# A change to a kernel

A Trainium2 kernel in raw Bass. Each change is traced through the code before it is run; then its result is given, and at the end why.

## The inputs

From the reference program:

~~~python
kernel_name = 'mk_gnn_ffn_d1_gnn_r8_d18d3a'
~~~

The reference program's inputs, by name, type and shape:

~~~text
x: float32 [12500, 256]
src: int32 [200000]
dst: int32 [200000]
edge_weight: float32 [200000]
L0_gnn_c1_w1: float32 [256, 256]
L0_gnn_c1_b1: float32 [256]
L0_gnn_c1_w2: float32 [256, 256]
L0_gnn_c1_b2: float32 [256]
L0_gnn_c1_g: float32 [256]
L0_gnn_c1_b: float32 [256]
L0_gnn_bn1_g: float32 [256]
L0_gnn_bn1_b: float32 [256]
L0_gnn_c2_w1: float32 [256, 256]
L0_gnn_c2_b1: float32 [256]
L0_gnn_c2_w2: float32 [256, 256]
L0_gnn_c2_b2: float32 [256]
L0_gnn_c2_g: float32 [256]
L0_gnn_c2_b: float32 [256]
L0_gnn_bn2_g: float32 [256]
L0_gnn_bn2_b: float32 [256]
L0_ffn_gamma: float32 [256]
L0_ffn_beta: float32 [256]
L0_ffn_Wr: float32 [256, 8]
L0_ffn_br: float32 [8]
L0_ffn_W1: float32 [8, 256, 512]
L0_ffn_b1: float32 [8, 512]
L0_ffn_W2: float32 [8, 512, 256]
L0_ffn_b2: float32 [8, 256]
~~~

## The kernel

This version passes the check below. Parts that the changes do not touch are left out, as marked.

~~~python
from contextlib import ExitStack, contextmanager
import concourse.bass as bass
from concourse import mybir
ALU = mybir.AluOpType
ACT = mybir.ActivationFunctionType
F32 = mybir.dt.float32
F32R = mybir.dt.float32r
BF16 = mybir.dt.bfloat16
I32 = mybir.dt.int32
U32 = mybir.dt.uint32
P = 128
EPS = 1e-5
NODES = 12500
C = 256
CG = C // P
NODE_TILES = -(-NODES // P)
NODES_PAD = NODE_TILES * P
# ... lines 18 to 22 left out
RING = 16
HALF = RING // 2
SUM_BANKS = 4
# ... lines 26 to 31 left out
BY_ROW = (70, 86)
TURN_RING = 17
TURN_BANKS = 3
TURN_CHECK = 5
# ... lines 36 to 43 left out
CHUNKS = NODES // COLS
REST = NODES - CHUNKS * COLS
GROUP = 7
GROUPS = NODE_TILES // GROUP
assert GROUPS * GROUP == NODE_TILES and GROUPS % 2 == 0
EXPERTS = 8
# ... lines 50 to 55 left out
TABLE_ROWS = TABLE_TILES * P
OUT_ROWS = NODES_PAD + P
def gate(eng, sem, value, passed):
    eng.wait_ge(sem, value)
    eng.sem_inc(passed, 1)
@contextmanager
def phase(nc, name):
# ... lines 63 to 66 left out
    with ExitStack() as ctx:
        yield (lambda n, shape, dt: ctx.enter_context(nc.sbuf_tensor(f"{name}_{n}", shape, dt)),
               lambda n, shape, dt: ctx.enter_context(nc.psum_tensor(f"{name}_{n}", shape, dt)),
# ... lines 70 to 72 left out
def plan_tiles(nc, d, t):
    with phase(nc, "pt") as (sb, ps, sem, ctx):
        K = STEP_CHUNKS
# ... lines 76 to 83 left out
        turned = ps("turned", [P, 4, 512], F32)
        s_iota = sem("iota")
        s_chain = sem("chain")
        s_exceeding = sem("exceeding")
        s_wide = sem("wide")
# ... lines 89 to 92 left out
        s_turned = sem("turned")
        s_out = sem("out")
        s_ident = sem("ident")
        s_pad = sem("pad")
        s_mask = sem("mask")
        s_table = sem("table")
        s_columns = sem("columns")
# ... lines 100 to 140 left out
            def link(ins):
                n[0] += 1
                ins.then_inc(s_chain, 1)
                dve.wait_ge(s_chain, n[0])
# ... lines 145 to 167 left out
            pe.matmul(wide_tiles[:, 0:1], t["ones"][:], exceeding[:], start=True, stop=True).then_inc(s_wide, 1)
# ... lines 169 to 182 left out
def plan_steps(nc, d, t):
    with phase(nc, "pl") as (sb, ps, sem, ctx):
        K = STEP_CHUNKS
# ... lines 186 to 189 left out
        entry = sb("entry", [P, K], F32)
# ... lines 191 to 204 left out
        count = ps("count", [P, 512], F32)
        turned = ps("turned", [P, 4, 512], F32)
        s_in = sem("in")
        s_iota = sem("iota")
        s_chain = sem("chain")
        s_entered = sem("entered")
        s_count = sem("count")
        s_tile = sem("tile")
        s_node = sem("node")
# ... lines 214 to 217 left out
        s_turned = sem("turned")
# ... lines 219 to 247 left out
            def link(ins):
                n[0] += 1
                ins.then_inc(s_chain, 1)
                dve.wait_ge(s_chain, n[0])
# ... lines 252 to 303 left out
        G = GROUP
        x = sb("x", [P, 2, G, C], F32)
        stats = sb("stats", [P, G, 6], F32)
        moments = sb("moments", [P, G, 2], F32)
# ... lines 308 to 313 left out
        minus_half = sb("minus_half", [P, G], F32)
        turned = ps("turned", [P, 3, 512], F32)
        product = ps("product", [P, 4, 512], F32)
        s_w = sem("s_w")
        s_x = [sem("s_x0"), sem("s_x1")]
        s_stat = sem("s_stat")
        s_aggr = sem("s_aggr")
        s_var = sem("s_var")
        s_rstd = sem("s_rstd")
        s_kept = sem("s_kept")
        s_xn = sem("s_xn")
        s_turned = sem("s_turned")
# ... lines 326 to 331 left out
        passed = sem("passed")
        x_view = d["x"].rearrange("(n p) c -> p n c", p=P)
# ... lines 334 to 360 left out
                dve.tensor_copy(t["node_stats"][:, bass.ds(g * (2 * G), 2 * G)],
                                moments[:].rearrange("p g s -> p (g s)")).then_inc(s_kept, 1)
# ... lines 363 to 391 left out
                pool.memset(t["sums"][:, :, tile * P:(tile + tiles) * P], 0.0)
# ... lines 393 to 441 left out
            def store(g, u):
                act.wait_ge(s_h, (g + 3) * G)
                act.dma_start(h_view[:, bass.ds(g * G, G), :], h[:, u, :, :]).then_inc(s_stored[u], 16)
# ... lines 445 to 474 left out
        passed = sem("passed")
        sums = t["sums"]
# ... lines 477 to 532 left out
def sum_by_turns(nc, d, t, source, name):
    with phase(nc, name) as (sb, ps, sem, ctx):
# ... lines 535 to 546 left out
        s_column = [sem(f"s_column{b}") for b in range(len(BY_ROW))]
# ... lines 548 to 551 left out
        passed = sem("passed")
        sums = t["sums"]
# ... lines 554 to 609 left out
        def _(pe):
            pe.sem_inc(s_multiplied, TURN)
            with pe.Fori(0, TURNS) as i:
                for p in range(TURN):
# ... lines 614 to 624 left out
                    for g in range(CG):
                        last = pe.matmul(partial[:, p % TURN_BANKS, g * P:(g + 1) * P],
# ... lines 627 to 651 left out
def normalize_sums(nc, d, t, layer):
    with phase(nc, layer + "_ns") as (sb, ps, sem, ctx):
        U = 2
        sums = t["sums"]
# ... lines 656 to 663 left out
        stats = sb("stats", [P, CG, CHUNKS + 1, 6], F32)
        moments = sb("moments", [P, CG, 2], F32)
        scale = sb("scale", [P, CG], F32)
# ... lines 667 to 669 left out
        s_w = sem("s_w")
# ... lines 671 to 677 left out
        s_var = sem("s_var")
        s_rstd = sem("s_rstd")
        s_chain = sem("s_chain")
        s_first = sem("s_first")
        s_relu = sem("s_relu")
        passed = sem("passed")
# ... lines 684 to 711 left out
        def _(pe):
            pe.wait_ge(s_w_low, 1)
            pe.sem_inc(s_z, U)
            def product_of(chunk, u, col, cols):
# ... lines 716 to 718 left out
                for co in range(CG):
                    for k in range(CG):
                        for n, (w_part, part) in enumerate(parts):
                            last = pe.matmul(z[:, u * CG + co, 0:cols], w_part[:, k, co * P:(co + 1) * P],
                                             part[:, u, k, 0:cols], start=(k == 0 and n == 0),
                                             stop=(k == CG - 1 and n == 2))
                last.then_inc(s_z, 1)
            over_chunks(pe, product_of)
        @block.scalar
        def _(act):
            act.preload_act_table(ACT.Relu)
            act.sem_inc(s_biased, U * CG)
            act.wait_ge(s_w, 96)
            act.activation(w2_high[:], w2[:], ACT.Copy).then_inc(s_w_high, 1)
            def split_high(chunk, u, col, cols):
                gate(act, s_z, chunk + 1, passed)
                act.activation(high[:, u, :, 0:cols], sums[:, :, bass.ds(col, cols)], ACT.Copy).then_inc(s_high, 1)
            def add_bias(chunk, u, col, cols):
                gate(act, s_z, U + chunk + 1, passed)
                for co in range(CG):
                    act.activation(sums[:, co, bass.ds(col, cols)], z[:, u * CG + co, 0:cols], ACT.Identity,
                                   bias=b2[:, co:co + 1]).then_inc(s_biased, 1)
            def first_norm(chunk, u, col, cols):
                for co in range(CG):
                    v = sums[:, co, bass.ds(col, cols)]
                    act.activation(v, v, ACT.Relu, bias=shift[:, co:co + 1],
                                   scale=scale[:, co:co + 1]).then_inc(s_relu, 1)
# ... lines 746 to 749 left out
        def _(pool):
            for n in range(2):
                pool.wait_ge(s_var, n + 1)
                for co in range(CG):
                    pool.tensor_tensor(moments[:, co, 1:2], moments[:, co, 1:2], t["minus_half"][:],
                                       ALU.pow).then_inc(s_rstd, 1)
        @block.vector
        def _(dve):
            n = [0]
            def link(ins):
                n[0] += 1
                ins.then_inc(s_chain, 1)
                dve.wait_ge(s_chain, n[0])
            def statistics(ready, counted_from):
                def of_chunk(chunk, u, col, cols):
                    for co in range(CG):
                        gate(dve, ready, chunk * CG + (counted_from + co + 1), passed)
                        dve.bn_stats(stats[:, co, bass.ds(chunk, 1), :].rearrange("p a s -> p (a s)"),
                                     sums[:, co, bass.ds(col, cols)]).then_inc(s_stats, 1)
                return of_chunk
            def coefficients(which, to_scale, to_shift):
                dve.wait_ge(s_stats, (which + 1) * CG * (CHUNKS + 1))
                for co in range(CG):
                    link(dve.bn_aggr(moments[:, co, :], stats[:, co, :, :].rearrange("p a s -> p (a s)")))
                dve.tensor_scalar(moments[:, :, 1], moments[:, :, 1], EPS, None, ALU.add).then_inc(s_var, 1)
                dve.wait_ge(s_rstd, (which + 1) * CG)
# ... lines 776 to 778 left out
            def split_low(chunk, u, col, cols):
                dve.wait_ge(s_high, chunk + 1)
                dve.tensor_tensor(low[:, u, :, 0:cols], sums[:, :, bass.ds(col, cols)],
                                  high[:, u, :, 0:cols].bitcast(F32), ALU.subtract).then_inc(s_low, 1)
            dve.wait_ge(s_w, 96)
            dve.wait_ge(s_w_high, 1)
            dve.tensor_tensor(w2_low[:], w2[:], w2_high[:].bitcast(F32), ALU.subtract).then_inc(s_w_low, 1)
            over_chunks_lagging(dve, split_low, statistics(s_biased, U * CG))
            coefficients(0, scale[:], shift[:]).then_inc(s_first, 1)
            over_chunks(dve, statistics(s_relu, 0))
            coefficients(1, t["bn_scale"][:], t["bn_shift"][:])
def project_hidden(nc, d, t):
    with phase(nc, "ph") as (sb, ps, sem, ctx):
# ... lines 792 to 799 left out
        s_w = sem("s_w")
# ... lines 801 to 805 left out
        passed = sem("passed")
# ... lines 807 to 815 left out
        def _(sp):
            sp.dma_start(w1[:], d["c2_w1"].rearrange("(k p) c -> p k c", p=P)).then_inc(s_w, 16)
            sp.dma_start(b1[:], d["c2_b1"].partition_broadcast(P)).then_inc(s_w, 16)
            for u in range(U):
                sp.sem_inc(s_stored[u], 16)
            def store(i, chunk, u, tiles):
                sp.wait_ge(s_h, (chunk + 1) * TILES if tiles == TILES else CHUNKS * TILES + LAST)
                sp.dma_start(h_view[:, bass.ds(chunk * TILES, tiles), :], h[:, u, 0:tiles, :]
                             ).then_inc(s_stored[u], 16)
            over_chunks(sp, store)
            sp.wait_ge(s_stored[0], 16 * (CHUNKS // U + 2))
            sp.wait_ge(s_stored[1], 16 * (CHUNKS // U + 1))
            sp.wait_ge(s_w, 32)
        @block.scalar
        def _(act):
            act.preload_act_table(ACT.Relu)
            def norm(i, chunk, u, tiles):
                gate(act, s_product, (chunk + 1) * TILES, passed)
                for k in range(CG):
                    act.activation(a[:, u, k, 0:tiles * P], t["sums"][:, k, bass.ds(chunk * COLS, tiles * P)],
                                   ACT.Relu, bias=t["bn_shift"][:, k:k + 1],
                                   scale=t["bn_scale"][:, k:k + 1]).then_inc(s_a, 1)
            over_chunks(act, norm)
        @block.tensor
        def _(pe):
            pe.wait_ge(s_w, 32)
            pe.sem_inc(s_product, U * TILES)
            def multiply(i, chunk, u, tiles):
                for j in range(tiles):
# ... lines 845 to 848 left out
                    for k in range(CG):
                        last = pe.matmul(product[:, j, 0:C], a[:, u, k, j * P:(j + 1) * P], w1[:, k, :],
                                         start=(k == 0), stop=(k == CG - 1))
                    last.then_inc(s_product, 1)
            over_chunks(pe, multiply)
        @block.vector
        def _(dve):
            dve.wait_ge(s_w, 32)
            dve.sem_inc(s_biased, TILES)
            def bias(i, chunk, u, tiles):
                for j in range(tiles):
                    n = chunk * TILES + j
                    dve.wait_ge(s_product, U * TILES + n + 1)
                    if j == 0:
                        dve.wait_ge(s_stored[u], i * 16 + 16)
                    dve.tensor_tensor(biased[:, u, j, :], product[:, j, 0:C], b1[:], ALU.add).then_inc(s_biased, 1)
                dve.wait_ge(s_a, (chunk + 1) * CG)
                dve.tensor_scalar(t["sums"][:, :, bass.ds(chunk * COLS, tiles * P)],
                                  t["zeros"][:, 0:1].unsqueeze(1).to_broadcast([P, CG, tiles * P]), 0.0, None, ALU.add)
            over_chunks(dve, bias)
        @block.gpsimd
        def _(pool):
            def relu(i, chunk, u, tiles):
                for j in range(tiles):
                    gate(pool, s_biased, TILES + chunk * TILES + j + 1, passed)
                    if j == 0:
                        gate(pool, s_stored[u], i * 16 + 16, passed)
                    pool.tensor_scalar(h[:, u, j, :], biased[:, u, j, :], 0.0, None, ALU.max).then_inc(s_h, 1)
# ... lines 877 to 896 stand in the diff
        which = sb("which", [P, G, E], U32)
        which_f = sb("which_f", [P, G, E], F32)
        experts_i = sb("experts_i", [P, G, E], I32)
        experts = sb("experts", [P, G, E], F32)
        slots_of = sb("slots_of", [P, G, E], F32)
        chosen = sb("chosen", [P, 2, G, E], F32)
        both = sb("both", [P, G, E], F32)
        of_group = sb("of_group", [P, E], F32)
        carried = sb("carried", [P, E], F32)
# ... lines 906 to 918 stand in the diff
        ps_c = ps("ps_c", [P, 512], F32)
# ... lines 920 to 942 stand in the diff
        s_ratio = sem("s_ratio")
# ... lines 944 to 1055 stand in the diff
                    pe.matmul(ps_c[:, j * E:G * E], t["ones"][:],
                              both[:, 0:G - j, :].rearrange("p g e -> p (g e)"), start=False, stop=False)
# ... lines 1058 to 1085 stand in the diff
            pool.iota(token_i[:], [[P, G]], base=-GROUP * P, channel_multiplier=1).then_inc(s_const, 1)
# ... lines 1087 to 1238 stand in the diff
        counts_ps = ps("counts_ps", [P, 512], F32)
        counts = sb("counts", [P, E], I32)
        tiles_i = sb("tiles_i", [P, E], I32)
        tiles = sb("tiles", [P, E], F32)
        base = sb("base", [P, E], F32)
        tile_i = sb("tile_i", [P, L], I32)
        tile_no = sb("tile_no", [P, L], F32)
        within = sb("within", [P, L], F32)
        entered = sb("entered", [P, L], F32)
        expert = sb("expert", [P, L], F32)
        first = sb("first", [P, L], F32)
        s_counts = sem("s_counts")
        s_iota = sem("s_iota")
        s_chain = sem("s_chain")
        block = ctx.enter_context(nc.Block())
        @block.sync
        def _(sp):
            biases, *weights = t["ffn_loaded"]
            sp.dma_start(t["ffn_b1"][:], d["b1"].rearrange("e h -> (e h)").partition_broadcast(P)).then_inc(biases, 16)
            sp.dma_start(t["ffn_b2"][:], d["b2"].rearrange("e c -> (e c)").partition_broadcast(P)).then_inc(biases, 16)
            for e in range(E):
# ... lines 1260 to 1264 left out
        def _(pe):
            pe.matmul(counts_ps[:, 0:E], t["ones"][:], t["chosen_by"][:], start=True, stop=True).then_inc(s_counts, 1)
# ... lines 1267 to 1270 left out
        def _(dve):
            n = [0]
            def link(ins):
                n[0] += 1
                ins.then_inc(s_chain, 1)
                dve.wait_ge(s_chain, n[0])
            dve.wait_ge(s_counts, 1)
            link(dve.tensor_scalar(counts[:], counts_ps[:, 0:E], float(P - 1), None, ALU.add))
            link(dve.tensor_scalar(tiles_i[:], counts[:], 7, None, ALU.logical_shift_right))
            link(dve.tensor_copy(tiles[:], tiles_i[:]))
            dve.wait_ge(s_iota, 1)
            link(dve.tensor_copy(tile_no[:], tile_i[:]))
            link(dve.tensor_copy(within[:], tile_i[:]))
            link(dve.memset(expert[:], 0.0))
            link(dve.memset(base[:], 0.0))
            for e in range(1, E):
                link(dve.tensor_tensor(base[:, e:e + 1], base[:, e - 1:e], tiles[:, e - 1:e], ALU.add))
                link(dve.tensor_scalar(entered[:], tile_no[:], base[:, e:e + 1], None, ALU.is_ge))
                link(dve.tensor_tensor(expert[:], expert[:], entered[:], ALU.add))
                link(dve.tensor_scalar(entered[:], entered[:], tiles[:, e - 1:e], None, ALU.mult))
                link(dve.tensor_tensor(within[:], within[:], entered[:], ALU.subtract))
            link(dve.tensor_scalar(first[:], within[:], float(P), None, ALU.mult))
            link(dve.scalar_tensor_tensor(first[:], expert[:], float(NODES_PAD), first[:], ALU.mult, ALU.add))
            link(dve.tensor_copy(t["tile_slot"][:], first[0:1, :]))
            link(dve.tensor_copy(t["tile_expert"][:], expert[0:1, :]))
TABLES = 12
ROWS_HELD = 6
# ... lines 1298 to 1301 left out
def run_experts(nc, d, t):
    with phase(nc, "ffn") as (sb, ps, sem, ctx):
        E = EXPERTS
# ... lines 1305 to 1308 left out
        table = sb("table", [P, TABLES, 2], I32)
        rows = sb("rows", [P, ROWS_HELD, C], F32)
# ... lines 1311 to 1319 left out
        primer = sb("primer", [P, 2], I32)
# ... lines 1321 to 1342 left out
        s_scatter = sem("s_scatter")
        s_free = sem("s_free")
        passed = sem("passed")
# ... lines 1346 to 1348 left out
        def _(sp):
            def load(tile, k):
                first = sp.value_load(t["tile_slot"][0:1, bass.ds(tile, 1)], min_val=0, max_val=TABLE_ROWS - P)
                sp.dma_start(table[:, k, :], d["table"][bass.ds(first, P), :]).then_inc(s_table[k], 16)
# ... lines 1353 to 1362 left out
        def _(pool):
# ... lines 1364 to 1368 left out
            pool.dma_start(primer[:], d["src"][0:P, 0:2]).then_inc(s_scatter, 16)
            pool.sem_inc(s_free, TABLES)
            for k in range(GATHER_AHEAD):
                gather(k, 0, k)
            with pool.Fori(0, FFN_ROUNDS) as i:
                for k in range(F):
# ... lines 1375 to 1380 left out
                    pool.indirect_dma_start(d["out"], bass.IndirectOffsetOnAxis(ap=table[:, k, 0:1], axis=0),
                                            result[:, k % 2, :], None, compute_op=ALU.add).then_inc(s_scatter, 16)
            pool.wait_ge(s_scatter, 16 * (1 + FFN_TILES))
# ... lines 1384 to 1386 left out
        def _(pe):
            def turn_rows(s, k, round_):
# ... lines 1389 to 1391 left out
                for g in range(CG):
                    last = pe.transpose(ps_x[:, g * P:(g + 1) * P], rows[:, k % ROWS_HELD, g * P:(g + 1) * P],
# ... lines 1394 to 1397 left out
            def first_product(s, q, e):
# ... lines 1399 to 1401 left out
                for g in range(CG):
                    for n, (rows_part, w_part) in enumerate(parts):
                        last = pe.matmul(ps_1[:, q, :], rows_part[:, q, g, :],
# ... lines 1405 to 1407 left out
            def turn_hidden(s, q):
                pe.wait_ge(s_hidden, 2 + s + 1)
                for g in range(HG):
                    last = pe.transpose(ps_h[:, q, g * P:(g + 1) * P], hidden[:, q, g * P:(g + 1) * P], t["ident"][:])
                last.then_inc(s_hturn, 1)
            def second_product(s, q, e):
# ... lines 1414 to 1416 left out
                for g in range(HG):
                    for n, (rows_part, w_part) in enumerate(parts):
                        last = pe.matmul(ps_2[:, q, 0:C], rows_part[:, q, g * P:(g + 1) * P],
# ... lines 1420 to 1445 left out
        def _(act):
# ... lines 1447 to 1455 left out
            def scale_rows(s, q):
# ... lines 1457 to 1459 left out
                for g in range(CG):
                    act.activation(xT[:, q, g, :], ps_x[:, g * P:(g + 1) * P], ACT.Identity,
                                   bias=t["beta"][:, g:g + 1], scale=t["gamma"][:, g:g + 1]).then_inc(s_xT, 1)
# ... lines 1463 to 1476 left out
            with act.Fori(0, FFN_ROUNDS) as i:
                for k in range(F):
# ... lines 1479 to 1485 left out
                    act.activation(result[:, q, :], yb[:, q, :], ACT.Copy,
                                   scale=table[:, k, 1:2].bitcast(F32)).then_inc(s_result, 1)
# ... lines 1488 to 1537 left out
def kernel_program(nc, d):
    with ExitStack() as ctx:
        sb = lambda n, s, dt: ctx.enter_context(nc.sbuf_tensor(n, s, dt))
        t = {
            "ident": sb("ident", [P, P], F32),
            "ones": sb("ones", [P, P], F32),
            "before": sb("before", [P, P], F32),
            "minus_half": sb("minus_half", [P, 1], F32),
# ... lines 1546 to 1548 left out
            "bn_scale": sb("bn_scale", [P, CG], F32),
            "bn_shift": sb("bn_shift", [P, CG], F32),
            "gamma": sb("gamma", [P, CG], F32),
            "beta": sb("beta", [P, CG], F32),
# ... lines 1553 to 1557 left out
            "node_stats": sb("node_stats", [P, NODE_TILES * 2], F32),
        }
        with ExitStack() as edges:
# ... lines 1561 to 1563 left out
            with nc.sbuf_tensor("pad_slots", [P, TABLE_ROWS // P, 2], I32) as pad:
# ... lines 1565 to 1569 left out
            t["sums"] = edges.enter_context(nc.sbuf_tensor("sums", [P, CG, NODES_PAD + P], F32))
# ... lines 1571 to 1626 left out
~~~

## The check

Each version is built for the chip and then run in the instruction-level simulator with its race detector on. The run must end, and the outputs must be finite and agree with the reference within bounds. A version can fail by a data race, a semaphore race, a deadlock, NaN or inf, wrong values, a read of memory that it has not written, or a refusal by the build. The simulator fills memory that was never written with NaN and refuses most reads of bytes that still belong to an earlier tile.

## Change 1, to the kernel above

~~~diff
--- before.py
+++ after.py
@@ -877,20 +877,23 @@
             over_chunks(pool, relu)
 def route_tokens(nc, d, t):
     with phase(nc, "rt") as (sb, ps, sem, ctx):
-        G, E = GROUP, EXPERTS
+        G, E, N = GROUP, EXPERTS, GROUPS
         BANKS = (G + 1) // 2
         x = sb("x", [P, 2, G, C], F32)
-        y = sb("y", [P, G, CG, P], F32)
-        residual = sb("residual", [P, G, C], F32)
-        x1 = sb("x1", [P, G, C], F32)
-        l1 = sb("l1", [P, G, C], F32)
-        tokens = sb("tokens", [P, G, C], F32)
-        affine = sb("affine", [P, 2, CG, P], F32)
+        y = sb("y", [P, CG, G * P], F32)
+        residual = sb("residual", [P, 2, G, C], F32)
+        x1 = sb("x1", [P, 2, G, C], F32)
+        tokens = sb("tokens", [P, 2, G, C], F32)
+        turned = sb("turned", [P, 2, C], F32)
+        node_down = sb("node_down", [P, NODE_TILES], F32)
         stats = sb("stats", [P, G, 6], F32)
         moments = sb("moments", [P, 2, G, 2], F32)
         down = sb("down", [P, 2, G], F32)
         wr = sb("wr", [P, CG, E], F32)
+        wr_scaled = sb("wr_scaled", [P, CG, E], F32)
+        beta_wide = sb("beta_wide", [P, CG, P], F32)
         br = sb("br", [P, G, E], F32)
+        bias = sb("bias", [P, G, E], F32)
         minus_half = sb("minus_half", [P, G], F32)
         logits = sb("logits", [P, G, E], F32)
         top = sb("top", [P, G, E], F32)
@@ -906,13 +909,12 @@
         place = sb("place", [P, G, E], F32)
         picked = sb("picked", [P, 2, G, E], F32)
         slot_f = sb("slot_f", [P, 2, G], F32)
-        slot = sb("slot", [P, 2, 2, G], I32)
+        slot = sb("slot", [P, SLOT_BUFS, 2, G], I32)
         gap = sb("gap", [P, G], F32)
         ratio = sb("ratio", [P, G], F32)
         total = sb("total", [P, G], F32)
         token_i = sb("token_i", [P, G], I32)
-        entry = sb("entry", [P, 2, 2, G, 2], I32)
-        primer = sb("primer", [P, 2, 2], I32)
+        entry = sb("entry", [P, SLOT_BUFS, 2, G, 2], I32)
         ps_y = ps("ps_y", [P, BANKS, 2, C], F32)
         ps_t = ps("ps_t", [P, 2, 512], F32)
         ps_l = ps("ps_l", [P, 512], F32)
@@ -920,23 +922,25 @@
         s_w = sem("s_w")
         s_const = sem("s_const")
         s_const2 = sem("s_const2")
+        s_wide = sem("s_wide")
+        s_bias = sem("s_bias")
         s_x = [sem("s_x_in0"), sem("s_x_in1")]
+        s_node_down = sem("s_node_down")
         s_y = sem("s_y")
         s_turned = sem("s_turned")
+        s_res = sem("s_res")
         s_read = sem("s_read")
-        s_res = sem("s_res")
         s_x1 = sem("s_x1")
-        s_x1_stored = sem("s_x1_stored")
+        s_x1_stored = [sem("s_x1_stored0"), sem("s_x1_stored1")]
         s_stat = sem("s_stat")
         s_aggr = sem("s_aggr")
-        s_var = sem("s_var")
+        s_scaled_var = sem("s_scaled_var")
         s_rstd = sem("s_rstd")
         s_down = sem("s_down")
-        s_l1 = sem("s_l1")
         s_token = sem("s_token")
-        s_token_stored = sem("s_token_stored")
+        s_token_stored = [sem("s_token_stored0"), sem("s_token_stored1")]
         s_back = sem("s_back")
-        s_affine = sem("s_affine")
+        s_column = sem("s_column")
         s_logit = sem("s_logit")
         s_chain = sem("s_chain")
         s_gap = sem("s_gap")
@@ -944,112 +948,95 @@
         s_both = sem("s_both")
         s_place = sem("s_place")
         s_entry = sem("s_entry")
-        s_scatter = [sem("s_scatter0"), sem("s_scatter1")]
-        passed = sem("passed")
+        s_scatter = [sem(f"s_scatter{b}") for b in range(SLOT_BUFS)]
         x_view = d["x"].rearrange("(n p) c -> p n c", p=P)
         out_view = d["out"].rearrange("(n p) c -> p n c", p=P)
         token_view = d["tokens"].rearrange("(n p) c -> p n c", p=P)
         block = ctx.enter_context(nc.Block())
-        def over_groups(eng, body):
-            for g in (0, 1):
-                body(0, g, g)
-            with eng.Fori(1, GROUPS // 2 - 1) as r:
-                for u in range(2):
-                    body(r, r * 2 + u, u)
-            for g in (GROUPS - 2, GROUPS - 1):
-                body(GROUPS // 2 - 1, g, g % 2)
-        def is_group(g, which):
-            return isinstance(g, int) and g == which
         @block.sync
         def _(sp):
+            def load(g):
+                if g >= 2:
+                    sp.wait_ge(s_x1, g - 1)
+                sp.dma_start(x[:, g % 2, :, :], x_view[:, g * G:(g + 1) * G, :]).then_inc(s_x[g % 2], 16)
+            load(0)
+            load(1)
             sp.dma_start(wr[:], d["wr"].rearrange("(k p) e -> p k e", p=P)).then_inc(s_w, 16)
             for g in range(G):
                 sp.dma_start(br[:, g, :], d["br"].partition_broadcast(P)).then_inc(s_w, 16)
-            sp.sem_inc(s_x1, 2)
-            sp.sem_inc(s_x1_stored, 16)
-            sp.sem_inc(s_token_stored, 16)
-            def move(g, u):
+            for g in range(N):
                 sp.wait_ge(s_x1, g + 1)
-                sp.dma_start(x[:, u, :, :], x_view[:, bass.ds(g * G, G), :]).then_inc(s_x[u], 16)
-            def store(g):
-                sp.wait_ge(s_x1, 2 + g + 1)
-                sp.dma_start(out_view[:, bass.ds(g * G, G), :], x1[:]).then_inc(s_x1_stored, 16)
+                sp.dma_start(out_view[:, g * G:(g + 1) * G, :], x1[:, g % 2, :, :]).then_inc(s_x1_stored[g % 2], 16)
+                if g + 2 < N:
+                    load(g + 2)
                 sp.wait_ge(s_token, (g + 1) * G)
-                sp.dma_start(token_view[:, bass.ds(g * G, G), :], tokens[:]).then_inc(s_token_stored, 16)
-            move(0, 0)
-            with sp.Fori(0, GROUPS // 2 - 1) as i:
-                move(i * 2 + 1, 1)
-                store(i * 2)
-                move(i * 2 + 2, 0)
-                store(i * 2 + 1)
-            move(GROUPS - 1, 1)
-            store(GROUPS - 2)
-            store(GROUPS - 1)
-            sp.wait_ge(s_x1_stored, 16 * (GROUPS + 1))
-            sp.wait_ge(s_token_stored, 16 * (GROUPS + 1))
+                sp.dma_start(token_view[:, g * G:(g + 1) * G, :], tokens[:, g % 2, :, :]
+                             ).then_inc(s_token_stored[g % 2], 16)
+            for u in range(2):
+                sp.wait_ge(s_x1_stored[u], 16 * (N // 2))
+                sp.wait_ge(s_token_stored[u], 16 * (N // 2))
         @block.scalar
         def _(act):
-            act.wait_ge(s_w, 16 * (G + 1))
             def batch_norm(g):
-                gate(act, s_turned, (g + 1) * G, passed)
+                if g > 0:
+                    act.wait_ge(s_turned, g * G)
+                for k in range(CG):
+                    act.activation(y[:, k, :], t["sums"][:, k, g * G * P:(g + 1) * G * P], ACT.Identity,
+                                   bias=t["bn_shift"][:, k:k + 1], scale=t["bn_scale"][:, k:k + 1]).then_inc(s_y, 1)
+            def first_norm(g):
+                act.wait_ge(s_x[g % 2], 16 * (g // 2 + 1))
+                if g >= 2:
+                    act.wait_ge(s_x1, g - 1)
+                if g == 0:
+                    act.wait_ge(s_node_down, 1)
                 for j in range(G):
-                    for k in range(CG):
-                        act.activation(y[:, j, k, :], t["sums"][:, k, bass.ds((g * G + j) * P, P)], ACT.Identity,
-                                       bias=t["bn_shift"][:, k:k + 1], scale=t["bn_scale"][:, k:k + 1]
-                                       ).then_inc(s_y, 1)
+                    node = g * G + j
+                    act.activation(residual[:, g % 2, j, :], x[:, g % 2, j, :], ACT.Identity,
+                                   bias=node_down[:, node:node + 1],
+                                   scale=t["node_stats"][:, node * 2 + 1:node * 2 + 2]).then_inc(s_res, 1)
             def ratio_of(g):
                 act.wait_ge(s_gap, g + 1)
                 act.activation(ratio[:], gap[:], ACT.Exp).then_inc(s_ratio, 1)
-            def turn_affine(g, u, j):
+            def copy_columns(g, j):
                 n = g * G + j
-                act.wait_ge(s_back, 2 + n + 1)
-                for k in range(CG):
-                    act.activation(affine[:, (u + j) % 2, k, :], ps_t[:, (u + j) % 2, k * P:(k + 1) * P], ACT.Identity,
-                                   bias=t["beta"][:, k:k + 1], scale=t["gamma"][:, k:k + 1]).then_inc(s_affine, 1)
-            def body(r, g, u):
-                if not is_group(g, 0):
-                    ratio_of(g - 1)
-                act.wait_ge(s_down, g * 2 + 1)
+                act.wait_ge(s_back, n + 1)
+                if n >= 2:
+                    act.wait_ge(s_logit, n - 1)
+                act.activation(turned[:, n % 2, :], ps_t[:, n % 2, 0:C], ACT.Copy).then_inc(s_column, 1)
+            def second_norm(g):
+                act.wait_ge(s_down, g + 1)
+                if g >= 2:
+                    act.wait_ge(s_token_stored[g % 2], 16 * (g // 2))
                 for j in range(G):
-                    act.activation(l1[:, j, :], x1[:, j, :], ACT.Identity, bias=down[:, 0, j:j + 1],
-                                   scale=moments[:, 0, j, 1:2]).then_inc(s_l1, 1)
-                if not is_group(g, GROUPS - 1):
-                    batch_norm(g + 1)
-                act.wait_ge(s_down, g * 2 + 2)
-                gate(act, s_token_stored, g * 16 + 16, passed)
-                for j in range(G):
-                    act.activation(tokens[:, j, :], l1[:, j, :], ACT.Identity, bias=down[:, 1, j:j + 1],
-                                   scale=moments[:, 1, j, 1:2]).then_inc(s_token, 1)
+                    act.activation(tokens[:, g % 2, j, :], x1[:, g % 2, j, :], ACT.Identity,
+                                   bias=down[:, g % 2, j:j + 1], scale=moments[:, g % 2, j, 1:2]).then_inc(s_token, 1)
                     if j > 0:
-                        turn_affine(g, u, j - 1)
-                turn_affine(g, u, G - 1)
+                        copy_columns(g, j - 1)
+                copy_columns(g, G - 1)
             act.preload_act_table(ACT.Exp)
             batch_norm(0)
-            over_groups(act, body)
-            ratio_of(GROUPS - 1)
+            first_norm(0)
+            for g in range(N):
+                if g + 1 < N:
+                    batch_norm(g + 1)
+                    first_norm(g + 1)
+                if g > 0:
+                    ratio_of(g - 1)
+                second_norm(g)
+            ratio_of(N - 1)
         @block.tensor
         def _(pe):
-            pe.wait_ge(s_w, 16 * (G + 1))
-            pe.sem_inc(s_turned, G)
-            pe.sem_inc(s_back, 2)
-            def logit(g, u, j):
-                n = g * G + j
-                pe.wait_ge(s_affine, (n + 1) * CG)
-                for k in range(CG):
-                    last = pe.matmul(ps_l[:, j * E:(j + 1) * E], affine[:, (u + j) % 2, k, :], wr[:, k, :],
-                                     start=(k == 0), stop=(k == CG - 1))
-                last.then_inc(s_logit, 1)
             def turn(g):
+                pe.wait_ge(s_y, (g + 1) * CG)
                 for j in range(G):
-                    n = g * G + j
-                    pe.wait_ge(s_y, (n + 1) * CG)
-                    if j % 2 == 0:
-                        pe.wait_ge(s_read, g * BANKS + j // 2 + 1)
+                    if j % 2 == 0 and g > 0:
+                        pe.wait_ge(s_read, (g - 1) * BANKS + j // 2 + 1)
                     for k in range(CG):
-                        last = pe.transpose(ps_y[:, j // 2, j % 2, k * P:(k + 1) * P], y[:, j, k, :], t["ident"][:])
+                        last = pe.transpose(ps_y[:, j // 2, j % 2, k * P:(k + 1) * P], y[:, k, j * P:(j + 1) * P],
+                                            t["ident"][:])
                     last.then_inc(s_turned, 1)
             def count(g):
-                pe.wait_ge(s_both, g + 2)
+                pe.wait_ge(s_both, g + 1)
                 pe.matmul(ps_c[:, 0:G * E], t["before"][:], both[:].rearrange("p g e -> p (g e)"),
                           start=True, stop=False)
                 for j in range(1, G):
@@ -1058,28 +1045,39 @@
                 for j in range(G):
                     last = pe.matmul(ps_c[:, j * E:(j + 1) * E], t["ones"][:], carried[:], start=False, stop=j == G - 1)
                 last.then_inc(s_place, 1)
-            def body(r, g, u):
-                if not is_group(g, 0):
-                    count(g - 1)
-                if not is_group(g, GROUPS - 1):
-                    turn(g + 1)
+            def logit(g, j):
+                n = g * G + j
+                pe.wait_ge(s_column, n + 1)
+                for k in range(CG):
+                    last = pe.matmul(ps_l[:, j * E:(j + 1) * E], turned[:, n % 2, k * P:(k + 1) * P],
+                                     wr_scaled[:, k, :], start=(k == 0), stop=(k == CG - 1))
+                last.then_inc(s_logit, 1)
+            def columns(g):
                 for j in range(G):
                     n = g * G + j
                     pe.wait_ge(s_token, n + 1)
-                    if j == 0:
-                        pe.wait_ge(s_both, g + 1)
-                    if j > 1:
-                        pe.wait_ge(s_affine, (n - 1) * CG)
+                    if n >= 2:
+                        pe.wait_ge(s_column, n - 1)
                     for k in range(CG):
-                        last = pe.transpose(ps_t[:, (u + j) % 2, k * P:(k + 1) * P],
-                                            tokens[:, j, k * P:(k + 1) * P], t["ident"][:])
+                        last = pe.transpose(ps_t[:, n % 2, k * P:(k + 1) * P],
+                                            tokens[:, g % 2, j, k * P:(k + 1) * P], t["ident"][:])
                     last.then_inc(s_back, 1)
                     if j > 0:
-                        logit(g, u, j - 1)
-                logit(g, u, G - 1)
+                        logit(g, j - 1)
+                logit(g, G - 1)
             turn(0)
-            over_groups(pe, body)
-            count(GROUPS - 1)
+            pe.wait_ge(s_wide, 2)
+            for k in range(CG):
+                last = pe.matmul(ps_l[:, 0:E], beta_wide[:, k, :], wr[:, k, :], start=(k == 0), stop=(k == CG - 1))
+            last.then_inc(s_bias, 1)
+            pe.wait_ge(s_const2, 3)
+            for g in range(N):
+                if g + 1 < N:
+                    turn(g + 1)
+                if g > 0:
+                    count(g - 1)
+                columns(g)
+            count(N - 1)
         @block.gpsimd
         def _(pool):
             pool.iota(experts_i[:], [[0, G], [1, E]], base=0, channel_multiplier=0).then_inc(s_const, 1)
@@ -1087,152 +1085,152 @@
             pool.memset(minus_half[:], -0.5).then_inc(s_const, 1)
             pool.memset(carried[:], 0.0).then_inc(s_const, 1)
             pool.wait_ge(s_const, 4)
-            for u in range(2):
-                pool.dma_start(primer[:, u, :], d["src"][0:P, 0:2]).then_inc(s_scatter[u], 16 * 2 * G)
-            def power(g, norm):
-                gate(pool, s_var, g * 2 + norm + 1, passed)
-                pool.tensor_tensor(moments[:, norm, :, 1], moments[:, norm, :, 1], minus_half[:],
-                                   ALU.pow).then_inc(s_rstd, 1)
-            def scatter(g, u, first, end):
+            def power(g):
+                pool.wait_ge(s_scaled_var, g + 1)
+                var = moments[:, g % 2, :, 1]
+                pool.tensor_tensor(var, var, minus_half[:], ALU.pow).then_inc(s_rstd, 1)
+            def scatter(g, first, end):
+                b = g % SLOT_BUFS
                 if first == 0:
-                    gate(pool, s_entry, g + 1, passed)
+                    pool.wait_ge(s_entry, g + 1)
                 for n in range(first, end):
                     j, c = divmod(n, 2)
-                    pool.indirect_dma_start(d["table"], bass.IndirectOffsetOnAxis(ap=slot[:, u, c, j:j + 1], axis=0),
-                                            entry[:, u, c, j, :], None).then_inc(s_scatter[u], 16)
-            def body(r, g, u):
-                power(g, 0)
-                if not is_group(g, 0) and not is_group(g, 1):
-                    scatter(g - 2, u, SCATTER_FIRST, 2 * G)
-                power(g, 1)
-                if not is_group(g, 0):
-                    scatter(g - 1, 1 - u, 0, SCATTER_FIRST)
-            over_groups(pool, body)
-            scatter(GROUPS - 2, 0, SCATTER_FIRST, 2 * G)
-            scatter(GROUPS - 1, 1, 0, 2 * G)
-            for u in range(2):
-                pool.wait_ge(s_scatter[u], 16 * 2 * G * (GROUPS // 2 + 1))
+                    pool.indirect_dma_start(d["table"], bass.IndirectOffsetOnAxis(ap=slot[:, b, c, j:j + 1], axis=0),
+                                            entry[:, b, c, j, :], None).then_inc(s_scatter[b], 16)
+            for g in range(N):
+                if g >= 2:
+                    scatter(g - 2, 0, G)
+                power(g)
+                if g >= 2:
+                    scatter(g - 2, G, 2 * G)
+            scatter(N - 2, 0, 2 * G)
+            scatter(N - 1, 0, 2 * G)
+            for b in range(SLOT_BUFS):
+                pool.wait_ge(s_scatter[b], 16 * 2 * G * len(range(b, N, SLOT_BUFS)))
         @block.vector
         def _(dve):
+            n = [0]
+            def link(ins):
+                n[0] += 1
+                ins.then_inc(s_chain, 1)
+                dve.wait_ge(s_chain, n[0])
+            stats_of = t["node_stats"][:].rearrange("p (n s) -> p n s", s=2)
+            dve.scalar_tensor_tensor(node_down[:], stats_of[:, :, 0], -1.0, stats_of[:, :, 1],
+                                     ALU.mult, ALU.mult).then_inc(s_node_down, 1)
             dve.wait_ge(s_const, 4)
             dve.tensor_copy(experts[:], experts_i[:]).then_inc(s_const2, 1)
             dve.wait_ge(s_const2, 1)
             dve.tensor_scalar(slots_of[:], experts[:], float(NODES_PAD), None, ALU.mult).then_inc(s_const2, 1)
-            dve.wait_ge(s_const2, 2)
-            dve.sem_inc(s_both, 1)
-            dve.sem_inc(s_read, BANKS)
-            links = LINKS_ROUTE
-            n = [0]
-            def link(g, ins):
-                n[0] += 1
-                ins.then_inc(s_chain, 1)
-                dve.wait_ge(s_chain, g * links + n[0])
-            def add_residual(r, g, u):
-                gate(dve, s_x[u], r * 16 + 16, passed)
-                for j in range(G):
-                    node = g * G + j
-                    dve.tensor_scalar(residual[:, j, :], x[:, u, j, :], t["node_stats"][:, bass.ds(node * 2, 1)],
-                                      t["node_stats"][:, bass.ds(node * 2 + 1, 1)], ALU.subtract,
-                                      ALU.mult).then_inc(s_res, 1)
+            for k in range(CG):
+                dve.tensor_scalar(beta_wide[:, k, :], t["ones"][:], t["beta"][:, k:k + 1], None,
+                                  ALU.mult).then_inc(s_wide, 1)
+            def logit_terms():
+                dve.wait_ge(s_w, 16 * (G + 1))
+                for k in range(CG):
+                    link(dve.tensor_scalar(wr_scaled[:, k, :], wr[:, k, :], t["gamma"][:, k:k + 1], None, ALU.mult))
+                dve.wait_ge(s_bias, 1)
+                dve.tensor_tensor(bias[:], ps_l[:, 0:E].unsqueeze(1).to_broadcast([P, G, E]), br[:],
+                                  ALU.add).then_inc(s_const2, 1)
+                dve.wait_ge(s_const2, 3)
+            def add_residual(g):
+                u = g % 2
                 for bank in range(BANKS):
                     first, end = bank * 2, min(bank * 2 + 2, G)
                     dve.wait_ge(s_res, g * G + end)
-                    dve.wait_ge(s_turned, G + g * G + end)
-                    dve.tensor_tensor(residual[:, first:end, :], ps_y[:, bank, 0:end - first, :],
-                                      residual[:, first:end, :], ALU.add).then_inc(s_read, 1)
-                gate(dve, s_x1_stored, g * 16 + 16, passed)
-                dve.wait_ge(s_read, (g + 2) * BANKS)
-                dve.scalar_tensor_tensor(x1[:], residual[:], 0.0, x[:, u, :, :], ALU.max, ALU.add).then_inc(s_x1, 1)
-            def variances(g, which, rows):
+                    dve.wait_ge(s_turned, g * G + end)
+                    dve.tensor_tensor(residual[:, u, first:end, :], ps_y[:, bank, 0:end - first, :],
+                                      residual[:, u, first:end, :], ALU.add).then_inc(s_read, 1)
+                if g >= 2:
+                    dve.wait_ge(s_x1_stored[u], 16 * (g // 2))
+                    dve.wait_ge(s_token, (g - 1) * G)
+                dve.wait_ge(s_x[u], 16 * (g // 2 + 1))
+                dve.wait_ge(s_read, (g + 1) * BANKS)
+                dve.scalar_tensor_tensor(x1[:, u, :, :], residual[:, u, :, :], 0.0, x[:, u, :, :], ALU.max,
+                                         ALU.add).then_inc(s_x1, 1)
+            def variances(g):
+                u = g % 2
+                dve.wait_ge(s_x1, g + 1)
                 for j in range(G):
-                    if which == 0 and j == 0:
-                        gate(dve, s_x1, 2 + g + 1, passed)
-                    if which == 1:
-                        dve.wait_ge(s_l1, g * G + j + 1)
-                    dve.bn_stats(stats[:, j, :], rows[:, j, :]).then_inc(s_stat, 1)
+                    dve.bn_stats(stats[:, j, :], x1[:, u, j, :]).then_inc(s_stat, 1)
                 for j in range(G):
-                    gate(dve, s_stat, g * 2 * G + which * G + j + 1, passed)
-                    dve.bn_aggr(moments[:, which, j, :], stats[:, j, :]).then_inc(s_aggr, 1)
-                dve.wait_ge(s_aggr, (g * 2 + which + 1) * G)
-                var = moments[:, which, :, 1]
-                dve.tensor_scalar(var, var, EPS, None, ALU.add).then_inc(s_var, 1)
-            def shift_down(g, which):
-                dve.wait_ge(s_rstd, g * 2 + which + 1)
-                dve.scalar_tensor_tensor(down[:, which, :], moments[:, which, :, 0], -1.0, moments[:, which, :, 1],
+                    dve.wait_ge(s_stat, g * G + j + 1)
+                    dve.bn_aggr(moments[:, u, j, :], stats[:, j, :]).then_inc(s_aggr, 1)
+                dve.wait_ge(s_aggr, (g + 1) * G)
+                var = moments[:, u, :, 1]
+                dve.tensor_scalar(var, var, 1.0 + EPS, EPS * EPS, ALU.mult, ALU.add).then_inc(s_scaled_var, 1)
+            def shift_down(g):
+                u = g % 2
+                dve.wait_ge(s_rstd, g + 1)
+                dve.scalar_tensor_tensor(down[:, u, :], moments[:, u, :, 0], -1.0, moments[:, u, :, 1],
                                          ALU.mult, ALU.mult).then_inc(s_down, 1)
             def choose(g):
-                n[0] = 0
-                gate(dve, s_logit, (g + 1) * G, passed)
-                dve.tensor_tensor(logits[:], ps_l[:, 0:G * E].rearrange("p (g e) -> p g e", g=G), br[:],
-                                  ALU.add).then_inc(s_chain, 1)
-                n[0] += 1
-                gate(dve, s_chain, g * links + n[0], passed)
+                dve.wait_ge(s_logit, (g + 1) * G)
+                link(dve.tensor_tensor(logits[:], ps_l[:, 0:G * E].rearrange("p (g e) -> p g e", g=G), bias[:],
+                                       ALU.add))
                 for j in range(G):
                     dve.max(top[:, j, :], logits[:, j, :]).then_inc(s_chain, 1)
                 n[0] += G
-                dve.wait_ge(s_chain, g * links + n[0])
+                dve.wait_ge(s_chain, n[0])
+                if g > 0:
+                    dve.wait_ge(s_ratio, g)
                 dve.tensor_tensor(gap[:], top[:, :, 1], top[:, :, 0], ALU.subtract).then_inc(s_gap, 1)
                 for j in range(G):
                     dve.max_index(which[:, j, :], top[:, j, :], logits[:, j, :]).then_inc(s_chain, 1)
                 n[0] += G
-                dve.wait_ge(s_chain, g * links + n[0])
-                link(g, dve.tensor_copy(which_f[:], which[:]))
+                dve.wait_ge(s_chain, n[0])
+                link(dve.tensor_copy(which_f[:], which[:]))
                 for c in range(2):
                     dve.tensor_tensor(chosen[:, c, :, :], experts[:], which_f[:, :, c:c + 1].to_broadcast([P, G, E]),
                                       ALU.is_equal).then_inc(s_chain, 1)
                 n[0] += 2
-                dve.wait_ge(s_chain, g * links + n[0])
+                dve.wait_ge(s_chain, n[0])
                 dve.tensor_tensor(both[:], chosen[:, 0, :, :], chosen[:, 1, :, :], ALU.add).then_inc(s_both, 1)
-            def weigh(r, g, u):
+            def weigh(g):
+                b = g % SLOT_BUFS
                 dve.wait_ge(s_ratio, g + 1)
-                link(g, dve.tensor_scalar(total[:], ratio[:], 1.0, None, ALU.add))
-                gate(dve, s_scatter[u], (r + 1) * (16 * 2 * G), passed)
-                weight = entry[:, u, :, :, :].bitcast(F32)
-                link(g, dve.reciprocal(weight[:, 0, :, 1], total[:]))
+                link(dve.tensor_scalar(total[:], ratio[:], 1.0, None, ALU.add))
+                if g >= SLOT_BUFS:
+                    dve.wait_ge(s_scatter[b], 16 * 2 * G * (g // SLOT_BUFS))
+                weight = entry[:, b, :, :, :].bitcast(F32)
+                link(dve.reciprocal(weight[:, 0, :, 1], total[:]))
                 dve.tensor_tensor(weight[:, 1, :, 1], weight[:, 0, :, 1], ratio[:], ALU.mult).then_inc(s_chain, 1)
                 dve.tensor_scalar(token_i[:], token_i[:], float(G * P), None, ALU.add).then_inc(s_chain, 1)
                 n[0] += 2
-                dve.wait_ge(s_chain, g * links + n[0])
+                dve.wait_ge(s_chain, n[0])
                 for c in range(2):
-                    dve.tensor_copy(entry[:, u, c, :, 0], token_i[:]).then_inc(s_chain, 1)
-                dve.wait_ge(s_both, g + 2)
+                    dve.tensor_copy(entry[:, b, c, :, 0], token_i[:]).then_inc(s_chain, 1)
+                dve.wait_ge(s_both, g + 1)
                 dve.tensor_reduce(of_group[:], both[:].rearrange("p g e -> p e g"), mybir.AxisListType.X,
                                   ALU.add).then_inc(s_chain, 1)
                 n[0] += 3
-            def find_slots(g, u):
+            def find_slots(g):
                 dve.wait_ge(s_place, g + 1)
-                link(g, dve.tensor_tensor(place[:], ps_c[:, 0:G * E].rearrange("p (g e) -> p g e", g=G), slots_of[:],
-                                          ALU.add))
+                link(dve.tensor_tensor(place[:], ps_c[:, 0:G * E].rearrange("p (g e) -> p g e", g=G), slots_of[:],
+                                       ALU.add))
                 for c in range(2):
                     dve.tensor_tensor(picked[:, c, :, :], place[:], chosen[:, c, :, :], ALU.mult).then_inc(s_chain, 1)
                 dve.tensor_tensor(carried[:], carried[:], of_group[:], ALU.add).then_inc(s_chain, 1)
                 n[0] += 3
-                dve.wait_ge(s_chain, g * links + n[0])
-                link(g, dve.tensor_reduce(slot_f[:], picked[:], mybir.AxisListType.X, ALU.add))
-                dve.tensor_copy(slot[:, u, :, :], slot_f[:]).then_inc(s_entry, 1)
-                assert n[0] == links, n[0]
-            def body(r, g, u):
-                former = r if u == 1 else r - 1
-                routes = not is_group(g, 0)
-                add_residual(r, g, u)
-                variances(g, 0, x1)
-                if routes:
+                dve.wait_ge(s_chain, n[0])
+                link(dve.tensor_reduce(slot_f[:], picked[:], mybir.AxisListType.X, ALU.add))
+                dve.tensor_copy(slot[:, g % SLOT_BUFS, :, :], slot_f[:]).then_inc(s_entry, 1)
+            for g in range(N):
+                add_residual(g)
+                variances(g)
+                if g == 0:
+                    logit_terms()
+                else:
                     choose(g - 1)
-                shift_down(g, 0)
-                if routes:
-                    weigh(former, g - 1, 1 - u)
-                variances(g, 1, l1)
-                if routes:
-                    find_slots(g - 1, 1 - u)
-                shift_down(g, 1)
-            over_groups(dve, body)
-            choose(GROUPS - 1)
-            weigh(GROUPS // 2 - 1, GROUPS - 1, 1)
-            find_slots(GROUPS - 1, 1)
+                shift_down(g)
+                if g > 0:
+                    weigh(g - 1)
+                    find_slots(g - 1)
+            choose(N - 1)
+            weigh(N - 1)
+            find_slots(N - 1)
             dve.tensor_copy(t["chosen_by"][:], carried[:]).then_inc(s_const2, 1)
-            dve.wait_ge(s_const2, 3)
-LINKS_ROUTE = 4 + 2 * GROUP + 7 + 5
-SCATTER_FIRST = 9
+            dve.wait_ge(s_const2, 4)
+SLOT_BUFS = 3
 def list_tiles(nc, d, t):
     with phase(nc, "lt") as (sb, ps, sem, ctx):
         E, L = EXPERTS, FFN_LIST
~~~

### Trace

1. Hunks in order.
- Buffers: `y` becomes `[P, CG, G * P]`. `residual`, `x1` and `tokens` get two slots. `l1`, `affine` and `primer` go. `turned`, `node_down`, `wr_scaled`, `beta_wide` and `bias` come. `slot` and `entry` get `SLOT_BUFS` = 3 slots.
- Semaphores: `s_wide`, `s_bias`, `s_node_down`, `s_scaled_var` and `s_column` are new. The store semaphores are split per slot and `s_scatter` is now three.
- Loops: `over_groups` goes and all engines unroll N = 14 groups.
- sync: loads of x come first, then `wr` and `br` on `s_w`. Stores go to slot `g % 2`.
- scalar: `first_norm` makes the residual, one norm replaces two, and `copy_columns` fills `turned`. Its `s_w` wait goes.
- tensor: its `s_w` wait goes. A bias matmul of `beta_wide` and `wr` into `ps_l` is added, and logits use `wr_scaled`.
- gpsimd: one power per group, and scatters lag by two groups.
- vector: `node_down`, `beta_wide` and `logit_terms` are added, and `variances` is merged.

2. Arithmetic of the merged norm. Before, r1 = (v+e)^-1/2, and the second variance is v/(v+e). The product of both factors is ((v+e)(v/(v+e)+e))^-1/2 = (v(1+e)+e²)^-1/2. The new line has `1.0 + EPS, EPS * EPS, ALU.mult, ALU.add`, which is that expression. The mean after the first norm is zero, so `down` = -mean·factor suffices. For the residual, x·rstd + `node_down` with `node_down` = -mean·rstd equals the old `subtract, mult`. For logits, gamma moves into `wr` and beta·`wr` into a bias row: `beta_wide[c, m]` = beta[c], so the matmul gives the same row in all 128 partitions. The values agree.

3. Slots of x. `load(g)` waits `s_x1 >= g - 1`, that is, group g-2 finished. For g = 2 the value is 1. The DVE op for x1(0) had waited for `s_res` 7, so ACT's reads of x(0) are finished as well. The last, `load(13)`, waits for 12. This closes.

4. `residual` slot: `first_norm(g)` waits `s_x1 >= g - 1` before overwriting what x1(g-2) read. `y` has one slot, and `batch_norm(g)` waits `s_turned >= g * G`, which is every transpose of group g-1. For g = 13 that is 91. These hold.

5. `x1` slot at g = 2: `s_x1_stored[0] >= 16` is the store of group 0, and `s_token >= 7` covers ACT's reads. Statistics of group 0 ended before `s_aggr` 7 was passed. At g = 13 the waits are 96 and 84. `moments` and `down` of slot u are overwritten only after that `s_token` wait too, and Pool's power of g-2 was met through `s_rstd`. Ordered.

6. `tokens` slot: `second_norm(g)` waits `s_token_stored[g % 2] >= 16 * (g // 2)`. PE's reads of group g-2 were met by ACT itself through `s_back` in `copy_columns`. For `ps_t`, PE at n >= 2 waits `s_column >= n - 1`, the copy of n-2. For `turned`, ACT waits `s_logit >= n - 1`, the logit of n-2. Correct pairs.

7. Which waits left with the removed lines on PE? `pe.wait_ge(s_w, 16 * (G + 1))` stood at the head of the tensor block and guarded `wr`. The new tensor block still reads `wr` directly: `pe.matmul(ps_l[:, 0:E], beta_wide[:, k, :], wr[:, k, :], ...)`. In front of it are only `turn(0)` and `pe.wait_ge(s_wide, 2)`.

8. Can either wait carry `s_w` transitively? `turn(0)` waits `s_y >= 2`, from ACT's `batch_norm(0)`. With g = 0 that has no wait, and ACT's own `s_w` wait is gone. `s_read` is skipped by `g > 0`. The `s_wide` increments come from the two DVE writes of `beta_wide`, issued after DVE waited only for `s_const` 4 and `s_const2` 1. DVE's one wait for `s_w` is in `logit_terms`, called after `add_residual(0)` and `variances(0)`, hence after both `s_wide` increments. None of PE's inputs follows a completed `wr` load.

9. Could queue position save it? SP issues `load(0)`, `load(1)`, each 128·7·1 KiB = 896 KiB, and only then `wr`. The Trainium skill says that issue order on a DMA queue is not completion order, and that only the full semaphore count tells that data has landed. PE's 14 transposes give a time, not an order. So the DMA write of `wr` and the PE read of `wr` are unordered. Depending on timing, PE reads landed data or bytes that the load has not written yet, but the pair is unordered on each schedule.

10. Does DVE read `wr` and `br` safely? `logit_terms` waits `s_w >= 128`, all eight DMAs. `bias` waits `s_bias`, and PE waits `s_const2 >= 3` before it may write logits to `ps_l`. `wr_scaled` is linked before that increment. Those accesses are ordered.

11. `ps_l` later: logits of g need `s_token` of g, hence `s_down` g+1, issued after `choose(g - 1)` had read `ps_l` and passed its link. `both` is rewritten in `choose(g)` after `find_slots(g - 1)` waited `s_place` g. `gap` waits `s_ratio`. These are fine.

12. Scatter slots: `weigh(3)` waits `s_scatter[0] >= 224`, which is 14 DMAs of group 0. The last counts for b = 0, 1, 2 are 5, 5 and 4 groups, as `len(range(b, N, 3))` gives.

13. Deadlock? At g = 2 Pool waits `s_entry` 1 from `find_slots(0)` in DVE trip 1, before power(2). PE at g = 1 waits `s_both` 1 from `choose(0)`, which needs logits of group 0 only. PE's wait for `s_const2` 3 needs `turn(0)` only, already issued. No cycle is seen.

14. Space: the five large buffers rise from about 50 KiB (six) to 63 KiB. The other residents of `t` are partly left out, so no total can be formed.

15. Weighing: the one fault found is PE's read of `wr` with no order against its load. It is present on every schedule. The forecast is that the race detector reports `wr`, DMA write against matmul read, at the start of the phase.

Verdict before the run: it fails with a data race (chance of passing: 4 in 100).

### Result

The version failed with a data race.

~~~text
RaceCondition: Single-core race (core 0)
READ(rt_wr) without proper synchronization with prior op WRITE(rt_wr) that updates rt_s_w to 16, but this READ only waited on rt_s_w >= 0 since its last clear or decrement (3139 increments before that are not counted). The prior op is SDMA packets on HWDGE queue of SP (qSPDynamicHW) engines 0,1,2,3,4,5,6,7,8,9,10,11,12,13,14,15 (#4711 on engine 0).
Prior Instruction I-21766 :  SP DMACopy out=[dt.float32@rt_wr_set:[[16, 128], [8, 2], [1, 8]]] in=[dt.float32@in_wr_set:[[8, 128], [1024, 2], [1, 8]]] queue=qSPDynamicHW mode=Copy oob_is_err=True cce_op=AluOpType.bypass single_packet=False ant_dge_precooked=True  update:S[rt_s_w]+=16
Current Instruction I-22489 :  PE Matmult wait:S[rt_s_wide]>=2 out=[dt.float32@rt_ps_l_set:[[512, 128], [1, 8]]] in=[dt.float32@rt_wr_set:[[16, 128], [1, 8]], dt.float32@rt_beta_wide_set:[[256, 128], [1, 128]]] start_tensor_calc=True stop_tensor_calc=False tile_size=(128, 128) tile_position=(0, 0) 
~~~

## Trying a fix

Steps 7 to 9 found this fault: I-21766 is SP's load of `wr`, I-22489 PE's bias matmul, which waits only for `rt_s_wide` 2 and so for 0 of `rt_s_w`. PE needs its own `s_w` wait for all G + 1 = 8 loads, 128, placed after `turn(0)`.

~~~diff
--- before.py
+++ after.py
@@ -1067,4 +1067,5 @@
                 logit(g, G - 1)
             turn(0)
+            pe.wait_ge(s_w, 16 * (G + 1))
             pe.wait_ge(s_wide, 2)
             for k in range(CG):
~~~

The count 128 is reached only when `wr` and all seven copies of `br` have landed, so the matmul follows the load. SP issues these eight DMAs before any wait of its own, so no cycle arises. No memory is added, and DVE's own wait for 128 stays. The remaining risk is a second fault hidden behind this early race; the slot counts, recounted for x, x1, tokens and scatters, close. Chance of passing: 88 in 100.

The patched version passed the check.

The patched version passed, which confirms that PE's missing order against the `wr` load was the race and that no second fault lay behind it in this check; it was not run on a chip. The patch cures the fault. It gives up only the bias matmul's freedom from the `br` loads, which share `s_w`; `turn(0)` still runs before the wait. PE did not strictly need a wait of its own: a DVE wait for `s_w` 128 in front of the writes of `beta_wide` would carry the same order to PE through `s_wide`; that was not run.

## Why change 1 failed

The removed `pe.wait_ge(s_w, 16 * (G + 1))` had protected the logit matmuls, PE's earlier readers of `wr`. With these eight loads in flight together on one semaphore, only its full count proves that any named one has landed.

On a chip the read is equally unordered: the Trainium skill's DMA page makes the completion semaphore the ordering a kernel has. A stale `wr` would spoil the logit bias; how often was not measured.

The trace in hindsight. The forecast was right, and steps 7 to 9 decided it.

Step 13 is too narrow twice. The wait for `s_const2` 3 does not need "`turn(0)` only": the third increment comes from the write of `bias`, which waits for `s_bias`, so it needs the bias matmul too. `choose(0)` does not need "logits of group 0 only": DVE reaches it after `add_residual(1)`, which needs `turn(1)`. PE issues both earlier in its order, so no cycle follows.

The patched version settles the doubts on space, deadlock and slots for this check, since it adds one line. The step on values rests on printed lines, except that the fill of `t["ones"]` is left out.

To carry over. When a rewrite removes a wait for a load from an engine's block, and that block keeps or adds a direct read of the loaded buffer, check that one of the waits before that read follows the load's full semaphore count.
